# A change to a kernel

A Trainium2 kernel in raw Bass. Each change is traced through the code before it is run; then its result is given, and at the end why.

## The inputs

From the reference program:

~~~python
kernel_name = 'mk_prb_d1_jaxref_r8_0ba156'
~~~

The reference program's inputs, by name, type and shape:

~~~text
L0_attn_X: float32 [2, 1024, 256]
L0_attn_W_in: float32 [256, 768]
L0_attn_b_in: float32 [768]
L0_attn_W_out: float32 [256, 256]
L0_attn_b_out: float32 [256]
L0_attn_gamma: float32 [256]
L0_attn_beta: float32 [256]
L0_ffn_gate_w: float32 [16, 256]
L0_ffn_w_gate: float32 [16, 256, 176]
L0_ffn_w_up: float32 [16, 256, 176]
L0_ffn_w_down: float32 [16, 176, 256]
L0_ffn_sw_gate: float32 [256, 352]
L0_ffn_sw_up: float32 [256, 352]
L0_ffn_sw_down: float32 [352, 256]
~~~

## The kernel

This version passes the check below. Parts that the changes do not touch are left out, as marked.

~~~python
from contextlib import ExitStack
import concourse.bass as bass
from concourse import mybir
P = 128
TOKENS, D, BATCH = 2048, 256, 2
TILES = TOKENS // P
G = 4
GROUPS = TILES // G
TILES_B = TILES // BATCH
DC = D // P
ROT = D // 2
HALF = ROT // 2
E, TOP, CAP = 16, 4, 128
# ... lines 14 to 19 stand in the diff
IS = 352
SC = [P, P, IS - 2 * P]
ROW = D + E
SLOT_A, SLOT_B = 8, 16
# ... lines 24 to 27 left out
RANK_OFF = 64 - 15 / 32
# ... lines 29 to 36 stand in the diff
        ("D", 3, 0), ("D", 3, 1))
KEYS = ((), (0,), (1, 2), (3, 4), (5,), (6,), (7,), (8, 9), (10, 11), (12,), (13,), (14,), (15,), (), (), ())
SUMS = {9: 0, 14: 1}
M_BANK = ((5, 5), (4, 0))
# ... lines 41 to 51 left out
AX = mybir.AxisListType
C_ID = 0
# ... lines 54 to 59 left out
C_ALL = C_SPARE + 1
# ... lines 61 to 63 left out
H_IB = H_EXP + E
# ... lines 65 to 71 stand in the diff
            return ctx.enter_context(nc.sbuf_tensor(name, shape, dt))
        def sem(name):
            return ctx.enter_context(nc.semaphore(name))
        def sems(name, n):
            return [sem(f"{name}{i}") for i in range(n)]
        rows = nc.dram_tensor("rows", (TOKENS + CAP, ROW), F32, kind="Internal").ap()
        ysum = nc.dram_tensor("ysum", (TOKENS + CAP, D), F32, kind="Internal").ap()
        cst, hst = sb("cst", [P, C_ALL]), sb("hst", [P, H_ALL], F16)
        ident = cst[:, C_ID:C_ID + P]
# ... lines 81 to 98 stand in the diff
        k_all = yin = x_all
        xn_all = sb("xn_all", [P, TILES, XW])
# ... lines 101 to 108 left out
        zero = acc[:, :, :].rearrange("p b n -> p (b n)")[:, 0:ROW]
        cs, acol = sb("cs", [P, BATCH, 4]), sb("acol", [P, BATCH, DC])
        mx, left = sb("mx", [P, TILES, TOP + 8]), sb("left", [P, TILES, E])
        mask16 = sb("mask16", [P, TILES, E], F16)
        ex, em, wd = sb("ex", [P, TILES, E]), sb("em", [P, 3 * G, E]), sb("wd", [P, TILES, E])
        zsum, esum, einv = sb("zsum", [P, TILES]), sb("esum", [P, TILES]), sb("einv", [P, TILES])
# ... lines 115 to 117 left out
        one_junk = sb("one_junk", [P, 1])
        slot_e, idx = sb("slot_e", [P, E]), sb("idx", [P, E], I32)
        xg, eo = sb("xg", [P, G, ROW]), sb("eo", [P, G, D])
# ... lines 121 to 127 stand in the diff
        hot = home_b[:, :].bitcast(F16).rearrange("p (k n) -> p k n", k=2)
        n_a, n_b = G * SLOT_A * E, G * SLOT_B * E
        oa = hot[:, :, 0:n_a].rearrange("p k (t n) -> p k t n", t=G)
# ... lines 131 to 142 stand in the diff
            return ap.bitcast(F32)
# ... lines 144 to 158 stand in the diff
            sem(n) for n in ("mx_done", "left_done", "mask_done", "exs_done", "exp_done"))
        rank_done, ra_done, rb_done, hot_done, oat_done, oat_pool, table_done = (
            sem(n) for n in ("rank_done", "ra_done", "rb_done", "hot_done", "oat_done", "oat_pool", "table_done"))
        wd_chain, wd_done, tb_chain, spread_done, slot_done, idx_done = (
            sem(n) for n in ("wd_chain", "wd_done", "tb_chain", "spread_done", "slot_done", "idx_done"))
        xt_e, xgt_done, gu_done, silu_done, mid_done, d_done, eo_done, scat_done = (
            sem(n) for n in ("xt_e", "xgt_done", "gu_done", "silu_done", "mid_done", "d_done", "eo_done", "scat_done"))
        sh_done, sg_done, sm_done, hi_m, lo_m, dn_done, kept = (
            sem(n) for n in ("sh_done", "sg_done", "sm_done", "hi_m", "lo_m", "dn_done", "kept"))
        vsq_done, ksq_done, wp_done, w_done, prod_done, tab_done, acc_done = (
            sem(n) for n in ("vsq_done", "ksq_done", "wp_done", "w_done", "prod_done", "tab_done", "acc_done"))
        red_done, cs_done, comb_done, acol_done, aw_done, m_done, m_hi, m_lo = (
# ... lines 171 to 177 left out
        rows_v = rows.rearrange("(t p) d -> p t d", p=P)
        ysum_v = ysum.rearrange("(t p) d -> p t d", p=P)
        w_v = w_in.rearrange("(c p) n -> p c n", p=P)
# ... lines 181 to 184 left out
        def los_of(t):
            return t + 1 if t < 2 else 2 + t // 2
# ... lines 187 to 192 left out
        def _(sp):
# ... lines 194 to 201 left out
            def load_expert(e):
                j = e % G
                sp.dma_start(wgu[:, j, :, :], w_gu[e, :, :].rearrange("(c p) n -> p c n", p=P)).then_inc(ew_in[j], 16)
                sp.dma_start(wdn[:, j, 0, :], w_dn[e, 0:P, :]).then_inc(ew_in[j], 16)
                sp.dma_start(wdn[0:I2, j, 1, :], w_dn[e, P:I, :]).then_inc(ew_in[j], 16)
# ... lines 207 to 245 stand in the diff
                load_expert(e)
            sp.wait_ge(acc_done, TILES)
            sp.wait_ge(scat_done, 16 * E)
            for g in (2, 3, 0, 1):
                sp.dma_start(yin[:, g * G:(g + 1) * G, :], ysum_v[:, g * G:(g + 1) * G, :]).then_inc(y_in[g], 16)
            for t in range(0, 2 * G, 2):
                sp.wait_ge(ot_dve, min(t + 2, 5))
                if t >= G:
                    sp.wait_ge(ot_pool, (9, 11)[t // 2 - 2])
                sp.dma_start(out_v[:, t:t + 2, :], sh[:, t:t + 2, :]).then_inc(out_sent[t // 2], 16)
            for sent in out_sent:
# ... lines 257 to 262 stand in the diff
            pool.memset(minus_row[:, :], 0.0).then_inc(ones_set, 1)
            pool.memset(one_row[:, :], 1.0).then_inc(ones_set, 1)
            pool.memset(one_col[:, :], 1.0).then_inc(ones_set, 1)
            pool.memset(mx[:, :, 0:TOP], NO_LOGIT).then_inc(ones_set, 1)
            pool.memset(expo[:, :, 0], 0.5).then_inc(ones_set, 1)
# ... lines 268 to 273 stand in the diff
                pool.wait_ge(rr_done, k + 1)
                nc.gpsimd.tensor_tensor(vv[:, a:b], mv[:, a:b, 1], rr[:, a:b], ALU.mult).then_inc(v2_pool, 1)
                nc.gpsimd.tensor_scalar(nm[:, a:b], mv[:, a:b, 0], -1.0, 0.0, ALU.mult, ALU.add).then_inc(v2_pool, 1)
# ... lines 277 to 297 left out
            def tokens_half(g):
                pool.wait_ge(hot_done, 2 * g + 1)
                pool.wait_ge(table_done, g - 1)
# ... lines 301 to 310 stand in the diff
                pool.wait_ge(wq_done, 2)
                pool.wait_ge(bqc_done, 1)
                nc.gpsimd.tensor_copy(wqt[:, :, 0], bqc[:, :]).then_inc(wq_done, 1)
# ... lines 314 to 324 left out
            def weights(k):
                a, b = G * k, G * k + G
                pool.wait_ge(vsq_done, b)
                pool.wait_ge(ksq_done, b)
                nc.gpsimd.tensor_tensor(wprod[:, a:b], nrm[:, a:b, 0], nrm[:, a:b, 1], ALU.mult).then_inc(wp_done, 1)
                pool.wait_ge(wp_done, k + 1)
# ... lines 331 to 342 stand in the diff
                if e + 3 < E:
# ... lines 344 to 349 stand in the diff
                nc.gpsimd.tensor_tensor(sh[:, t, :], sh[:, t, :], yin[:, t, :], ALU.add).then_inc(ot_pool, 1)
# ... lines 351 to 358 left out
                add_y(t)
# ... lines 360 to 366 stand in the diff
            nc.scalar.activation(one_junk[:, :], one_col[:, :], ACT.Exp).then_inc(table_set, 1)
            def weights_hi(k, cs_, n, after):
                act.wait_ge(wf_done, after)
# ... lines 370 to 380 left out
            def keep_keys(i):
                act.wait_ge(k_done, i + 1)
                nc.scalar.activation(k_all[:, i, :], bank[4 + i % 2][:, 0:D], ACT.Copy).then_inc(k_kept, 1)
# ... lines 384 to 393 left out
            def square(t, keys):
                if t >= 2:
                    act.wait_ge(ksq_done if keys else vsq_done, t - 1)
                if keys:
# ... lines 398 to 403 stand in the diff
            hi_one(1)
            for t in range(TILES):
# ... lines 406 to 415 left out
                for i in KEY_STEPS[t] if t != 2 else ():
# ... lines 417 to 436 stand in the diff
                g, c = q // 3, q % 3
                n, k = SC[c], q % 2
                if q >= 2:
                    act.wait_ge(sm_done, q - 1)
                act.wait_ge(sh_done, q + 1)
                nc.scalar.activation(sg[0:n, k, :], bank[pair][0:n, :], ACT.Silu).then_inc(sg_done, 1)
# ... lines 443 to 454 left out
            def silu(e):
# ... lines 456 to 459 left out
                nc.scalar.activation(sil[:, k, 0, :], bank[k][:, 0:P], ACT.Silu).then_inc(silu_done, 1)
                nc.scalar.activation(sil[0:I2, k, 1, :], bank[k][0:I2, 2 * P:3 * P], ACT.Silu).then_inc(silu_done, 1)
            def weigh(e):
                j = e % G
                if e >= G:
                    act.wait_ge(scat_done, 16 * (e - G + 1))
                act.wait_ge(d_done, e + 1)
                nc.scalar.activation(eo[:, j, :], bank[5][:, 0:D], ACT.Copy, scale=xg[:, j, D + e:D + e + 1]).then_inc(eo_done, 1)
            def scaled_out(b):
                act.wait_ge(acol_done, 2 * b + 2)
                act.wait_ge(mix_in, 32)
                for c in range(DC):
                    nc.scalar.activation(aw[:, b, c, :], wo[:, c, :], ACT.Copy, scale=acol[:, b, c:c + 1]).then_inc(aw_done, 1)
# ... lines 473 to 478 stand in the diff
            shared(0, 0)
# ... lines 480 to 486 left out
            for e in range(E):
                last = FILL[e - 1] if e else ("S", 0, 1)
# ... lines 489 to 515 left out
        def _(dve):
# ... lines 517 to 570 left out
            def one_hots(g):
# ... lines 572 to 583 left out
                nc.vector.tensor_tensor(oa[:, k, :, :].rearrange("p t (a e) -> p t a e", e=E), ra[:, :, :].unsqueeze(2).to_broadcast([P, G, SLOT_A, E]),
                                        iota_a.unsqueeze(1).to_broadcast([P, G, SLOT_A, E]), ALU.is_equal).then_inc(hot_done, 1)
# ... lines 586 to 594 stand in the diff
                dve.wait_ge(wd_chain, 5 * k + 1)
                nc.vector.tensor_reduce(esum[:, a:b], em[:, 0:n, :], axis=AX.X, op=ALU.add).then_inc(wd_chain, 1)
                dve.wait_ge(wd_chain, 5 * k + 3)
                nc.vector.scalar_tensor_tensor(esum[:, a:b], zsum[:, a:b], 1e-20, esum[:, a:b], ALU.mult, ALU.add).then_inc(wd_chain, 1)
                dve.wait_ge(wd_chain, 5 * k + 4)
                nc.vector.reciprocal(einv[:, a:b], esum[:, a:b]).then_inc(wd_chain, 1)
                dve.wait_ge(wd_chain, 5 * k + 5)
                nc.vector.tensor_tensor(wd[:, a:b, :], em[:, 0:n, :], einv[:, a:b].unsqueeze(2).to_broadcast([P, n, E]), ALU.mult).then_inc(wd_done, 1)
            def fold(c, cols, row):
                n = cols.stop - cols.start
# ... lines 605 to 628 stand in the diff
                nc.vector.tensor_tensor(wkvr_s[:, c, 1, 0:VR], wf[:, c, 0:VR], f(wkvr_s[:, c, 0, 0:VR]), ALU.subtract).then_inc(wlo_done, 1)
# ... lines 630 to 638 stand in the diff
                if t % 2 == 0 and t // 2 + 1 < TILES // 2:
                    lo_pair(t // 2 + 1)
                if t == 0:
                    dve.wait_ge(whi_done, 3)
                    nc.vector.tensor_tensor(wkvr_s[:, :, 1, VR:VRK], wf[:, :, VR:VRK], f(wkvr_s[:, :, 0, VR:VRK]), ALU.subtract).then_inc(klo_done, 1)
                if t == 3:
# ... lines 645 to 666 stand in the diff
            dve.wait_ge(tb_chain, 1)
            nc.vector.tensor_reduce(tb[:, :], diag[:, :, :], axis=AX.X, op=ALU.add).then_inc(tb_chain, 1)
            dve.wait_ge(tb_chain, 2)
            nc.vector.tensor_tensor(spread[:, :, :], tb[:, :].unsqueeze(1).to_broadcast([P, SLOT_A, SLOT_B]),
                                    cst[:, C_ASEL:C_ASEL + SLOT_A].unsqueeze(2).to_broadcast([P, SLOT_A, SLOT_B]), ALU.mult).then_inc(spread_done, 1)
            dve.wait_ge(slot_done, 1)
# ... lines 673 to 678 stand in the diff
# ... lines 679 to 685 left out
            def keep(n):
# ... lines 687 to 690 left out
                nc.vector.tensor_tensor(sh[:, pair, :], sh[:, pair, :], bank[unit_bank(n)][:, :].rearrange("p (j n) -> p j n", j=2), ALU.add).then_inc(kept, 1)
            def gated(e):
# ... lines 693 to 698 stand in the diff
# ... lines 699 to 724 left out
            def columns(b):
# ... lines 726 to 734 stand in the diff
            dve.wait_ge(pads_saved, 32)
            dve.wait_ge(zero_set, 2)
# ... lines 737 to 742 stand in the diff
                    columns(SUMS[e - 1])
                if e - 2 in SUMS:
# ... lines 745 to 750 left out
                if q is not None:
# ... lines 752 to 763 stand in the diff
# ... lines 764 to 791 left out
# ... lines 792 to 800 stand in the diff
                for c in range(DC):
                    nc.tensor.matmul(dst, shift[:, c, :], wi[:, c, cols], start=c == 0, stop=False)
# ... lines 803 to 815 stand in the diff
                    if c == 0:
                        pe.wait_ge(pow_done, 2)
                    last = nc.tensor.transpose(bank[t][:, c * P:(c + 1) * P], xn_all[:, t, c * P:(c + 1) * P], ident)
                last.then_inc(t_done, 1)
            def turn_pair(u):
                pe.wait_ge(norm_done, 2 * u)
                pe.wait_ge(lo_done, 1 if u == 1 else u)
                for j in range(2):
                    for c in range(DC):
                        last = nc.tensor.transpose(bank[(u + 1) % 2][:, (j * DC + c) * P:(j * DC + c + 1) * P], xn_all[:, 2 * u + j, c * P:(c + 1) * P], ident)
# ... lines 826 to 836 left out
            def keys(i):
                if i == 0:
                    pe.wait_ge(klo_done, 1)
                if i >= 2:
                    pe.wait_ge(k_kept, i - 1)
                for c in range(DC):
                    last = mm3(bank[4 + i % 2][:, 0:D], xt_all[:, i, 0, c, :], xt_all[:, i, 1, c, :], wkvr_s[:, c, 0, VR:VRK], wkvr_s[:, c, 1, VR:VRK],
                               c == 0, c == DC - 1)
                last.then_inc(k_done, 1)
# ... lines 846 to 860 left out
            def table(g):
                pe.wait_ge(hot_done, 2 * g + 2)
                for j in range(G):
# ... lines 864 to 870 left out
                    last = nc.tensor.matmul(bank[6][:, 0:E * SLOT_B], oat[:, g % 2, j, :], ob[:, g % 2, j, :], start=t == 0, stop=t == TILES - 1)
# ... lines 872 to 874 left out
# ... lines 875 to 880 stand in the diff
# ... lines 881 to 897 left out
            def shared_half(q, pair, k):
                g, c = q // 3, q % 3
                n = SC[c]
                for d in range(DC):
                    xr = xt_all[:, g * G:(g + 1) * G, :, d, :]
                    cols = slice(k * IS + c * P, k * IS + c * P + n)
                    last = mm3(bank[pair + k][0:n, :].rearrange("p (t n) -> p t n", n=P), sw_s[:, d, 0, cols], sw_s[:, d, 1, cols],
                               xr[:, :, 0, :], xr[:, :, 1, :], d == 0, d == DC - 1)
                return last
            def shared(q, pair):
                shared_half(q, pair, 0)
                shared_half(q, pair, 1).then_inc(sh_done, 1)
# ... lines 910 to 930 left out
            def turn_rows(e):
                pe.wait_ge(gath[e % G], 16 * (e // G + 1))
                if e == 0:
                    pe.wait_ge(k_kept, TILES)
                else:
                    pe.wait_ge(xgt_done, e)
                for c in range(DC):
                    last = nc.tensor.transpose(bank[4][:, c * P:(c + 1) * P], xg[:, e % G, c * P:(c + 1) * P], ident)
                last.then_inc(xt_e, 1)
            def gate_up(e):
# ... lines 941 to 945 left out
                for q, (lo_, n) in enumerate(((0, P), (P, P), (2 * P, UP2 + I2))):
                    for c in range(DC):
                        last = nc.tensor.matmul(bank[k][0:n, q * P:(q + 1) * P], wgu[:, j, c, lo_:lo_ + n], xgt[:, k, c, :], start=c == 0, stop=c == DC - 1)
                last.then_inc(gu_done, 1)
            def down(e):
# ... lines 951 to 954 left out
# ... lines 955 to 961 stand in the diff
                for q in range(4):
                    last = nc.tensor.matmul(bank[4][:, q:q + 1], acc[:, b, q * P:(q + 1) * P], one_col[:, :], start=True, stop=True)
# ... lines 964 to 970 left out
            def mixing(b, c):
                pe.wait_ge(aw_done, DC * (b + 1))
                pe.wait_ge(wq_done, 3)
                if b == 0:
# ... lines 975 to 983 stand in the diff
# ... lines 984 to 987 left out
# ... lines 988 to 1010 stand in the diff
# ... lines 1011 to 1053 left out
def kernel(L0_attn_X, L0_attn_W_in, L0_attn_b_in, L0_attn_W_out, L0_attn_b_out, L0_attn_gamma, L0_attn_beta,
# ... lines 1055 to 1058 left out
    order = np.concatenate([np.arange(0, ROT, 2), np.arange(1, ROT, 2), np.arange(ROT, D)])
# ... lines 1060 to 1066 stand in the diff
    sw = np.concatenate([np.asarray(L0_ffn_sw_gate), np.asarray(L0_ffn_sw_up)], axis=1)
    gamma, beta = np.asarray(L0_attn_gamma)[turned], np.asarray(L0_attn_beta)[turned]
# ... lines 1069 to 1072 left out
    trig = np.concatenate([cos, -cos, -sin, -sin], axis=1).astype(np.float32)
    p = np.arange(P)
    same = (p[:, None] % HALF) == (p[None, :] % HALF)
    consts = np.zeros((P, C_ALL), np.float32)
# ... lines 1077 to 1083 left out
    halfs = np.zeros((P, H_ALL), np.float16)
    halfs[:, H_TRI:H_TRI + P] = (p[:, None] < p[None, :]) / 16 - 64 * np.eye(P)
    halfs[:, H_ONE:H_ONE + P] = 1 / 16
    halfs[:, H_EXP:H_EXP + E] = (p[:, None] % E) == np.arange(E)[None, :]
    halfs[:, H_IB:H_IB + SLOT_B * E] = np.repeat(np.arange(SLOT_B) / 16 - 15 / 32, E)[None, :]
# ... lines 1089 to 1098 stand in the diff
    nc = bacc.Bacc("TRN2", target_bir_lowering=False, num_devices=1)
# ... lines 1100 to 1108 left out
~~~

## The check

Each version is built for the chip and then run in the instruction-level simulator with its race detector on. The run must end, and the outputs must be finite and agree with the reference within bounds. A version can fail by a data race, a semaphore race, a deadlock, NaN or inf, wrong values, a read of memory that it has not written, or a refusal by the build. The simulator fills memory that was never written with NaN and refuses most reads of bytes that still belong to an earlier tile.

## Change 1, to the kernel above

~~~diff
--- before.py
+++ after.py
@@ -14,6 +14,7 @@
 I = 176
 I2 = I - P
 UP2 = 64
+IP = 96
 GU = 2 * P + UP2 + I2
 VR = D + E
 VRK = VR + D
@@ -29,8 +30,8 @@
 ROUND = 12582912.0
 LOADS = ((0, 2), (2, 4), (4, 8), (8, 12), (12, 16))
 ROOTS = ((0, 2), (2, 4), (4, 6), (6, 8), (8, 12), (12, 16))
-KEY_STEPS = ((),) * 2 + ((0,), ()) + tuple((t - 3,) for t in range(4, TILES))
-KEYS_IN = 13
+KEY_STEPS = ((), (), (0,), (), (1,), (), (2,), (), (3,), (4,), (), (5,), (6,), (), (), (7,))
+KEYS_IN = 8
 CHOSEN, NO_LOGIT = -3e38, 3e38
 FILL = (("S", 0, 2), ("D", 0, 0), ("D", 0, 1), ("S", 1, 0), ("S", 1, 1), ("S", 1, 2), ("D", 1, 0), ("D", 1, 1),
         ("S", 2, 0), ("S", 2, 1), ("S", 2, 2), ("D", 2, 0), ("D", 2, 1), ("S", 3, 0), ("S", 3, 1), ("S", 3, 2),
@@ -65,7 +66,7 @@
 H_IA = H_IB + SLOT_B * E
 H_OFF = H_IA + SLOT_A * E
 H_ALL = H_OFF + 1
-def layer(nc, x, w_in, bias, b_out, wq_t, w_out, gb, gam_row, w_gu, w_dn, sw_gu, sw_last, sw_d, trig, consts, halfs, out):
+def layer(nc, x, w_in, bias, b_out, wq_t, w_out, gb, gam_row, bet_row, w_gu, w_dn, sw_gu, sw_last, sw_d, trig, consts, halfs, out):
     ctx = ExitStack()
     with ctx:
         def sb(name, shape, dt=F32):
@@ -81,18 +82,17 @@
         tri16, one16, exp16 = hst[:, H_TRI:H_TRI + P], hst[:, H_ONE:H_ONE + P], hst[:, H_EXP:H_EXP + E]
         iota_b = hst[:, H_IB:H_IB + SLOT_B * E].rearrange("p (b e) -> p b e", e=E)
         iota_a = hst[:, H_IA:H_IA + SLOT_A * E].rearrange("p (a e) -> p a e", e=E)
-        gb_cols = sb("gb_cols", [P, 2 * DC])
-        gam, bet = gb_cols[:, 0:DC], gb_cols[:, DC:2 * DC]
+        gb_cols = sb("gb_cols", [P, 3 * DC])
+        gam, bet, bq = gb_cols[:, 0:DC], gb_cols[:, DC:2 * DC], gb_cols[:, 2 * DC:3 * DC]
         bout_row = sb("bout_row", [1, D])
         one_col, expo = sb("one_col", [P, 1]), sb("expo", [P, G, 2])
         one_row, minus_row = sb("one_row", [1, P]), sb("minus_row", [1, P])
         last_gam, shift = sb("last_gam", [P, P]), sb("shift", [P, DC, P])
-        r_last = sb("r_last", [P, E])
         wkvr_s = sb("wkvr_s", [P, DC, 2, VRK], F32R)
         sw_s = sb("sw_s", [P, DC, 2, 2 * IS], F32R)
         swd_s = sb("swd_s", [P, 3, 2, D], F32R)
         wqt, wo, aw = sb("wqt", [P, DC, D]), sb("wo", [P, DC, D]), sb("aw", [P, BATCH, DC, D])
-        bqc = sb("bqc", [P, DC])
+        bqc, bqs = sb("bqc", [P, DC]), sb("bqs", [P, DC])
         trg = sb("trg", [P, TILES_B, D])
         wgu, wdn = sb("wgu", [P, G, DC, GU]), sb("wdn", [P, G, 2, D])
         x_all = sb("x_all", [P, TILES, D])
@@ -121,7 +121,7 @@
         xgt, sil, mid = sb("xgt", [P, 2, DC, P]), sb("sil", [P, 2, 2, P]), sb("mid", [P, 2, 2, P])
         smid_s = sb("smid_s", [P, 3, 2, G * P], F32R)
         home_a, home_b = sb("home_a", [P, 4 * G * P]), sb("home_b", [P, 8 * D])
-        wi = home_a[:, 0:DC * (VRK + D)].rearrange("p (c n) -> p c n", c=DC)
+        wi = home_a[:, 0:DC * VRK].rearrange("p (c n) -> p c n", c=DC)
         sg = home_a[:, 0:2 * G * P].rearrange("p (k n) -> p k n", k=2)
         smid = home_a[:, 2 * G * P:4 * G * P].rearrange("p (k n) -> p k n", k=2)
         wf = home_b[:, 0:DC * VRK].rearrange("p (c n) -> p c n", c=DC)
@@ -131,12 +131,15 @@
         oat = hot[:, :, n_a:2 * n_a].rearrange("p k (t n) -> p k t n", t=G)
         ob = hot[:, :, 2 * n_a:2 * n_a + n_b].rearrange("p k (t n) -> p k t n", t=G)
         ph = home_b[:, :].rearrange("p (j n) -> p j n", j=4)
-        w_flat = wgu[:, :, :, :].rearrange("p j c n -> p (j c n)")
-        sw = w_flat[:, 0:4 * IS].rearrange("p (c n) -> p c n", c=DC)
-        sw_b = w_flat[:, 4 * IS:6 * IS]
-        swd = w_flat[:, 6 * IS:6 * IS + 3 * D].rearrange("p (c n) -> p c n", c=3)
-        gam_b = eo[:, G - 1, :]
-        bin_row = eo[:, :, :].rearrange("p j n -> p (j n)")[0:1, 0:3 * D]
+        t_flat, a_flat = trg[:, :, :].rearrange("p t n -> p (t n)"), aw[:, :, :, :].rearrange("p b c n -> p (b c n)")
+        sw = t_flat[:, 0:4 * IS].rearrange("p (c h n) -> p c h n", c=DC, h=2)
+        swd = t_flat[:, 4 * IS:4 * IS + 2 * D].rearrange("p (c n) -> p c n", c=2)
+        sw_b = a_flat[:, 0:2 * IS].rearrange("p (h n) -> p h n", h=2)
+        swd_2 = a_flat[:, 2 * IS:2 * IS + D]
+        sw_v = sw_s[:, :, :, :].rearrange("p c k (h n) -> p c k h n", h=2)
+        gam_b, bet_b = eo[:, G - 1, :], eo[:, G - 2, :]
+        bin_row = eo[:, :, :].rearrange("p j n -> p (j n)")[0:1, 0:2 * D]
+        warm = sil[:, :, :, :].rearrange("p k h n -> p (k h n)")[:, 0:2 * P]
         m_s = wkvr_s[:, :, :, :].rearrange("p c h n -> p (c h n)")[:, 0:BATCH * DC * 2 * D].rearrange("p (b c h n) -> p b c h n", b=BATCH, c=DC, h=2)
         bank = [ctx.enter_context(nc.psum_tensor(f"bank{i}", [P, 512], F32)) for i in range(8)]
         def f(ap):
@@ -144,15 +147,17 @@
         x_in = sems("x_in", len(LOADS))
         id_in, cst_in, gb_in, vr_in, kq_in, sw_in, gr_in, mix_in, trg_in = (
             sem(n) for n in ("id_in", "cst_in", "gb_in", "vr_in", "kq_in", "sw_in", "gr_in", "mix_in", "trg_in"))
+        tails_set = sem("tails_set")
         zero_set, ones_set, table_set, pads_saved, ysum_set, xn_saved, wd_saved = (
             sem(n) for n in ("zero_set", "ones_set", "table_set", "pads_saved", "ysum_set", "xn_saved", "wd_saved"))
         ew_in, gath = sems("ew_in", G), sems("gath", G)
         bn_done, ag_done, ve_done, rr_done, vv_done, v2_done, v2_pool, pow_done, first_done, norm_done = (
             sem(n) for n in ("bn_done", "ag_done", "ve_done", "rr_done", "vv_done", "v2_done", "v2_pool", "pow_done", "first_done", "norm_done"))
-        bias_in, rl_in = sem("bias_in"), sem("rl_in")
+        bias_in, wd_pool, mb_done = sem("bias_in"), sem("wd_pool"), sem("mb_done")
+        sh_chain, warm_set = sem("sh_chain"), sem("warm_set")
         gl_done, sv_done, wf_done, whi_done, wlo_done, klo_done, bq_done, bqc_done, wq_done = (
             sem(n) for n in ("gl_done", "sv_done", "wf_done", "whi_done", "wlo_done", "klo_done", "bq_done", "bqc_done", "wq_done"))
-        swf_done, sw_hi, sw_lo = sem("swf_done"), sem("sw_hi"), sem("sw_lo")
+        swf_done, sw_hi, sw_lo, swd_hi, swd_lo = (sem(n) for n in ("swf_done", "sw_hi", "sw_lo", "swd_hi", "swd_lo"))
         t_done, hi_done, lo_done, vr_done, v_kept, k_done, k_kept = (
             sem(n) for n in ("t_done", "hi_done", "lo_done", "vr_done", "v_kept", "k_done", "k_kept"))
         mx_done, left_done, mask_done, exs_done, exp_done = (
@@ -207,39 +212,42 @@
             load_x(0)
             sp.dma_start(wi[:, :, 0:VR], w_v[:, :, 0:VR]).then_inc(vr_in, 16)
             load_x(1)
-            sp.dma_start(wi[:, :, VR:VRK + D], w_v[:, :, VR:VRK + D]).then_inc(kq_in, 16)
+            sp.dma_start(wi[:, :, VR:VRK], w_v[:, :, VR:VRK]).then_inc(kq_in, 16)
             load_x(2)
             load_x(3)
             sp.dma_start(cst[:, P:C_ALL], consts[:, P:C_ALL]).then_inc(cst_in, 16)
             sp.dma_start(hst[:, :], halfs).then_inc(cst_in, 16)
             load_x(4)
-            sp.dma_start(sw[:, :, :], sw_gu.rearrange("(c p) n -> p c n", p=P)).then_inc(sw_in, 16)
-            sp.dma_start(sw_b[:, :], sw_last.partition_broadcast(P)).then_inc(sw_in, 16)
-            sp.dma_start(swd[:, 0:2, :], sw_d[0:2 * P, :].rearrange("(c p) n -> p c n", p=P)).then_inc(sw_in, 16)
-            sp.dma_start(swd[0:SC[2], 2, :], sw_d[2 * P:IS, :]).then_inc(sw_in, 16)
+            sp.dma_start(t_flat[:, 0:4 * IS].rearrange("p (c n) -> p c n", c=DC), sw_gu.rearrange("(c p) n -> p c n", p=P)).then_inc(sw_in, 16)
+            sp.dma_start(a_flat[:, 0:2 * IS], sw_last.partition_broadcast(P)).then_inc(sw_in, 16)
+            sp.dma_start(swd[:, :, :], sw_d[0:2 * P, :].rearrange("(c p) n -> p c n", p=P)).then_inc(sw_in, 16)
+            sp.dma_start(swd_2[0:SC[2], :], sw_d[2 * P:IS, :]).then_inc(sw_in, 16)
             sp.dma_start(wqt[:, :, :], wq_t.rearrange("(c p) n -> p c n", p=P)).then_inc(gr_in, 16)
             sp.dma_start(gam_b, gam_row.partition_broadcast(P)).then_inc(gr_in, 16)
+            sp.dma_start(bet_b, bet_row.partition_broadcast(P)).then_inc(gr_in, 16)
             save_xn(0)
             sp.dma_start(ysum[0:TOKENS, :], x_rows).then_inc(ysum_set, 16)
             sp.wait_ge(zero_set, 1)
             sp.dma_start(rows[TOKENS:TOKENS + CAP, :], zero).then_inc(pads_saved, 16)
             sp.dma_start(ysum[TOKENS:TOKENS + CAP, :], zero[:, 0:D]).then_inc(pads_saved, 16)
             save_xn(1)
-            sp.dma_start(trg[:, :, :], trig.rearrange("(t p) c -> p t c", p=P)).then_inc(trg_in, 16)
+            sp.wait_ge(tails_set, 2)
+            load_expert(0)
+            load_expert(1)
             sp.dma_start(wo[:, :, :], w_out.rearrange("(c p) n -> p c n", p=P)).then_inc(mix_in, 16)
             sp.dma_start(bout_row[:, :], b_out).then_inc(mix_in, 16)
             save_xn(2)
             save_xn(3)
-            sp.wait_ge(wd_done, 1)
-            sp.dma_start(rows_v[:, 0:3 * G, D:ROW], wd[:, 0:3 * G, :]).then_inc(wd_saved, 16)
-            sp.wait_ge(sw_lo, 4)
-            sp.wait_ge(sw_hi, 4)
-            load_expert(0)
-            load_expert(1)
-            sp.wait_ge(wd_done, 2)
-            sp.dma_start(rows_v[:, 3 * G:TILES, D:ROW], wd[:, 3 * G:TILES, :]).then_inc(wd_saved, 16)
             load_expert(2)
             load_expert(3)
+            sp.wait_ge(wd_pool, 1)
+            sp.dma_start(rows_v[:, 0:3 * G, D:ROW], wd[:, 0:3 * G, :]).then_inc(wd_saved, 16)
+            sp.wait_ge(wd_done, 1)
+            sp.dma_start(rows_v[:, 3 * G:TILES, D:ROW], wd[:, 3 * G:TILES, :]).then_inc(wd_saved, 16)
+            sp.wait_ge(sw_hi, 3)
+            sp.wait_ge(sw_lo, 3)
+            sp.wait_ge(swd_lo, 2)
+            sp.dma_start(trg[:, :, :], trig.rearrange("(t p) c -> p t c", p=P)).then_inc(trg_in, 16)
             for e in range(G, E):
                 sp.wait_ge(gu_done, e - G + 1)
                 sp.wait_ge(d_done, e - G + 1)
@@ -257,6 +265,7 @@
                 sp.wait_ge(sent, 16)
         @block.gpsimd
         def _(pool):
+            pool.memset(warm, 1.1875).then_inc(warm_set, 1)
             pool.memset(zero, 0.0).then_inc(zero_set, 1)
             pool.memset(last_gam[:, :], 0.0).then_inc(ones_set, 1)
             pool.memset(shift[:, :, :], 0.0).then_inc(ones_set, 1)
@@ -268,6 +277,8 @@
             pool.memset(expo[:, :, 1], -0.5).then_inc(ones_set, 1)
             pool.wait_ge(ones_set, 8)
             pool.memset(minus_row[:, 0:1], -1.0).then_inc(ones_set, 1)
+            pool.memset(mid[:, :, 1, :], 0.0).then_inc(tails_set, 1)
+            pool.memset(wdn[:, :, 1, :], 0.0).then_inc(tails_set, 1)
             pool.memset(acc[:, :, :].rearrange("p b n -> p (b n)")[:, ROW:], 0.0).then_inc(zero_set, 1)
             def spread_of(k):
                 a, b = ROOTS[k]
@@ -301,10 +312,29 @@
                 for j in (2, 3):
                     t = G * g + j
                     nc.gpsimd.tensor_scalar(oat[:, g % 2, j, :], oa[:, g % 2, j, :], cst[:, C_TOK + t:C_TOK + t + 1], 0.0, ALU.mult, ALU.add).then_inc(oat_pool, 1)
+            def shares(a, b):
+                n = b - a
+                pool.wait_ge(exp_done, 1)
+                pool.wait_ge(mask_done, b // G)
+                both = left[:, a:b, :].rearrange("p t (k n) -> p t k n", k=2)
+                nc.gpsimd.tensor_tensor(both[:, :, 0, :], ex[:, a:b, 0:8], ex[:, a:b, 8:16], ALU.add).then_inc(sh_chain, 1)
+                nc.gpsimd.tensor_tensor(em[:, 0:n, :], ex[:, a:b, :], mask16[:, a:b, :], ALU.mult).then_inc(sh_chain, 1)
+                pool.wait_ge(sh_chain, 2)
+                nc.gpsimd.tensor_tensor(both[:, :, 1, :], em[:, 0:n, 0:8], em[:, 0:n, 8:16], ALU.add).then_inc(sh_chain, 1)
+                for k, m in enumerate((4, 2, 1)):
+                    pool.wait_ge(sh_chain, 3 + k)
+                    nc.gpsimd.tensor_tensor(both[:, :, :, 0:m], both[:, :, :, 0:m], both[:, :, :, m:2 * m], ALU.add).then_inc(sh_chain, 1)
+                pool.wait_ge(sh_chain, 6)
+                nc.gpsimd.tensor_scalar(zsum[:, a:b], both[:, :, 0, 0], 1e-20, 0.0, ALU.mult, ALU.add).then_inc(sh_chain, 1)
+                pool.wait_ge(sh_chain, 7)
+                nc.gpsimd.tensor_tensor(esum[:, a:b], zsum[:, a:b], both[:, :, 1, 0], ALU.add).then_inc(sh_chain, 1)
+                pool.wait_ge(sh_chain, 8)
+                nc.gpsimd.tensor_tensor(wd[:, a:b, :], em[:, 0:n, :], esum[:, a:b].unsqueeze(2).to_broadcast([P, n, E]), ALU.divide).then_inc(wd_pool, 1)
+            shares(0, 3 * G)
             tokens_half(2)
             tokens_half(3)
             def query_weights():
-                pool.wait_ge(gr_in, 32)
+                pool.wait_ge(bq_done, 1)
                 nc.gpsimd.tensor_tensor(wqt[:, :, :], wqt[:, :, :], gam_b.unsqueeze(1).to_broadcast([P, DC, D]), ALU.mult).then_inc(wq_done, 1)
                 pool.wait_ge(wq_done, 1)
                 nc.gpsimd.tensor_tensor(wqt[:, :, 1:D], wqt[:, :, 1:D], wqt[:, :, 0:1].to_broadcast([P, DC, D - 1]), ALU.subtract).then_inc(wq_done, 1)
@@ -331,12 +361,11 @@
                 nc.gpsimd.tensor_tensor(wtok[:, a:b], wprod[:, a:b], expo[:, :, 1], ALU.pow).then_inc(w_done, 1)
             pool.wait_ge(xn_saved, 16 * GROUPS)
             pool.wait_ge(pads_saved, 32)
+            pool.wait_ge(ysum_set, 16)
+            pool.wait_ge(wd_saved, 32)
             pool.wait_ge(idx_done, 1)
-            pool.wait_ge(wd_saved, 32)
             for e in range(3):
                 gather(e)
-            query_weights()
-            pool.wait_ge(ysum_set, 16)
             for e in range(E):
                 if e in WEIGHTS:
                     weights(WEIGHTS[e])
@@ -344,6 +373,8 @@
                     gather(e + 3)
                 if e:
                     scatter(e - 1)
+                if e == 2:
+                    query_weights()
             scatter(E - 1)
             def add_y(t):
                 pool.wait_ge(y_in[t // G], 16)
@@ -360,7 +391,6 @@
         @block.scalar
         def _(act):
             act.dma_start(gb_cols[:, :], gb).then_inc(gb_in, 16)
-            act.dma_start(r_last[:, :], w_in[0, D:VR].partition_broadcast(P)).then_inc(rl_in, 16)
             act.dma_start(bin_row, bias).then_inc(bias_in, 16)
             act.dma_start(cst[:, 0:P], consts[:, 0:P]).then_inc(id_in, 16)
             act.wait_ge(ones_set, 8)
@@ -398,6 +428,10 @@
                     nc.scalar.activation(junk[:, t % 2, :], k_all[:, t, :], ACT.Square, accum_out=nrm[:, t, 0:1]).then_inc(ksq_done, 1)
                 else:
                     nc.scalar.activation(junk[:, 2 + t % 2, :], vr_all[:, t, 0:D], ACT.Square, accum_out=nrm[:, t, 1:2]).then_inc(vsq_done, 1)
+            def shared_weights_hi(c):
+                act.wait_ge(swf_done, c + 1)
+                cols = slice(c * P, c * P + SC[c])
+                nc.scalar.activation(sw_v[:, :, 0, :, cols], sw[:, :, :, cols], ACT.Copy).then_inc(sw_hi, 1)
             weights_hi(0, 1, slice(0, VR), 2)
             hi_one(0)
             weights_hi(1, 0, slice(0, VR), 3)
@@ -417,20 +451,20 @@
                     keep_keys(i)
                 if t in (7, 11):
                     tokens_of((t - 7) // 4)
-                if t == 9:
-                    act.wait_ge(sw_in, 64)
-                    nc.scalar.activation(swd_s[:, 0:2, 0, :], swd[:, 0:2, :], ACT.Copy).then_inc(sw_hi, 1)
-                    nc.scalar.activation(swd_s[0:SC[2], 2, 0, :], swd[0:SC[2], 2, :], ACT.Copy).then_inc(sw_hi, 1)
-                if t in (5, 8):
-                    c = (t - 5) // 3
-                    act.wait_ge(swf_done, c + 1)
-                    nc.scalar.activation(sw_s[:, c, 0, :], sw[:, c, :], ACT.Copy).then_inc(sw_hi, 1)
+                if t == 5:
+                    shared_weights_hi(0)
                 if t == 12:
                     exps(0, 3 * G, 0)
-            keep_keys(KEYS_IN)
+            for i in range(KEYS_IN, KEYS_IN + 3):
+                keep_keys(i)
             tokens_of(3)
-            for i in range(KEYS_IN + 1, TILES):
+            for i in range(KEYS_IN + 3, TILES):
                 keep_keys(i)
+            shared_weights_hi(1)
+            shared_weights_hi(2)
+            act.wait_ge(sw_in, 64)
+            nc.scalar.activation(swd_s[:, 0:2, 0, :], swd[:, :, :], ACT.Copy).then_inc(swd_hi, 1)
+            nc.scalar.activation(swd_s[0:SC[2], 2, 0, :], swd_2[0:SC[2], :], ACT.Copy).then_inc(swd_hi, 1)
             act.wait_ge(table_set, 1)
             nc.scalar.activation(one_junk[:, :], one_col[:, :], ACT.Silu).then_inc(table_set, 1)
             def shared(q, pair):
@@ -473,6 +507,8 @@
             def mix_hi(b, c):
                 act.wait_ge(k_done, TILES)
                 act.wait_ge(m_done, b * DC + c + 1)
+                if c == 0:
+                    act.wait_ge(mb_done, b + 1)
                 nc.scalar.activation(m_s[:, b, c, 0, :], bank[M_BANK[b][c]][:, 0:D], ACT.Copy).then_inc(m_hi, 1)
             for t in range(2):
                 square(t, False)
@@ -586,9 +622,10 @@
                 dve.wait_ge(rb_done, g + 1)
                 nc.vector.tensor_tensor(ob[:, k, :, :].rearrange("p t (b e) -> p t b e", e=E), rb[:, :, :].unsqueeze(2).to_broadcast([P, G, SLOT_B, E]),
                                         iota_b.unsqueeze(1).to_broadcast([P, G, SLOT_B, E]), ALU.is_equal).then_inc(hot_done, 1)
-            def weights(a, b, k):
-                n = b - a
-                dve.wait_ge(exp_done, k + 1)
+            def weights(a, b):
+                n, k = b - a, 0
+                dve.wait_ge(wd_pool, 1)
+                dve.wait_ge(exp_done, 2)
                 dve.wait_ge(mask_done, b // G)
                 nc.vector.tensor_tensor(em[:, 0:n, :], ex[:, a:b, :], mask16[:, a:b, :], ALU.mult).then_inc(wd_chain, 1)
                 nc.vector.tensor_reduce(zsum[:, a:b], ex[:, a:b, :], axis=AX.X, op=ALU.add).then_inc(wd_chain, 1)
@@ -605,24 +642,34 @@
                 nc.vector.scalar_tensor_tensor(wf[:, c, cols], wi[:, c, cols], gam[:, c:c + 1], row[:, 0:n], ALU.mult, ALU.subtract).then_inc(wf_done, 1)
             def shared_fold(c):
                 dve.wait_ge(sw_in, 64)
-                nc.vector.tensor_tensor(sw[:, c, :], sw[:, c, :], sw_b[:, :], ALU.subtract).then_inc(swf_done, 1)
+                cols = slice(c * P, c * P + SC[c])
+                nc.vector.tensor_tensor(sw[:, :, :, cols], sw[:, :, :, cols], sw_b[:, :, cols].unsqueeze(1).to_broadcast([P, DC, 2, SC[c]]),
+                                        ALU.subtract).then_inc(swf_done, 1)
             def shared_rest(c):
                 dve.wait_ge(sw_hi, c + 1)
-                nc.vector.tensor_tensor(sw_s[:, c, 1, :], sw[:, c, :], f(sw_s[:, c, 0, :]), ALU.subtract).then_inc(sw_lo, 1)
+                cols = slice(c * P, c * P + SC[c])
+                nc.vector.tensor_tensor(sw_v[:, :, 1, :, cols], sw[:, :, :, cols], f(sw_v[:, :, 0, :, cols]), ALU.subtract).then_inc(sw_lo, 1)
             def down_rest():
-                dve.wait_ge(sw_hi, 4)
-                nc.vector.tensor_tensor(swd_s[:, 0:2, 1, :], swd[:, 0:2, :], f(swd_s[:, 0:2, 0, :]), ALU.subtract).then_inc(sw_lo, 1)
-                nc.vector.tensor_tensor(swd_s[0:SC[2], 2, 1, :], swd[0:SC[2], 2, :], f(swd_s[0:SC[2], 2, 0, :]), ALU.subtract).then_inc(sw_lo, 1)
+                dve.wait_ge(swd_hi, 2)
+                nc.vector.tensor_tensor(swd_s[:, 0:2, 1, :], swd[:, :, :], f(swd_s[:, 0:2, 0, :]), ALU.subtract).then_inc(swd_lo, 1)
+                nc.vector.tensor_tensor(swd_s[0:SC[2], 2, 1, :], swd_2[0:SC[2], :], f(swd_s[0:SC[2], 2, 0, :]), ALU.subtract).then_inc(swd_lo, 1)
+            def query_bias():
+                dve.wait_ge(gr_in, 48)
+                pq = ph[:, 3, :].rearrange("p (c n) -> p c n", c=DC)
+                nc.vector.tensor_tensor(pq, wqt[:, :, :], bet_b.unsqueeze(1).to_broadcast([P, DC, D]), ALU.mult).then_inc(bq_done, 1)
+                dve.wait_ge(bq_done, 1)
+                nc.vector.tensor_reduce(bqs[:, :], pq, axis=AX.X, op=ALU.add).then_inc(bq_done, 1)
+                dve.wait_ge(bq_done, 2)
+                nc.vector.tensor_tensor(bqc[:, :], bqs[:, :], bq, ALU.add).then_inc(bqc_done, 1)
             stats(0, 2)
             first_tiles()
             stats(2, 4)
             dve.wait_ge(gb_in, 16)
-            dve.wait_ge(rl_in, 16)
             dve.wait_ge(vr_in, 16)
-            nc.vector.tensor_tensor(wf[:, :, D:VR], wi[:, :, D:VR], r_last[:, :].unsqueeze(1).to_broadcast([P, DC, E]), ALU.subtract).then_inc(wf_done, 1)
-            dve.wait_ge(sv_done, 1)
+            dve.wait_ge(sv_done, 2)
+            nc.vector.tensor_tensor(wf[:, :, D:VR], wi[:, :, D:VR], bank[7][:, 0:E].unsqueeze(1).to_broadcast([P, DC, E]), ALU.subtract).then_inc(wf_done, 1)
             fold(1, slice(0, D), bank[5])
-            dve.wait_ge(sv_done, 2)
+            dve.wait_ge(sv_done, 3)
             fold(0, slice(0, D), bank[6])
             for k, c in enumerate((1, 0)):
                 dve.wait_ge(whi_done, k + 1)
@@ -630,9 +677,9 @@
                 lo_one(k)
             stats(4, 6)
             dve.wait_ge(kq_in, 16)
-            dve.wait_ge(sv_done, 3)
+            dve.wait_ge(sv_done, 4)
             fold(1, slice(VR, VRK), bank[4])
-            dve.wait_ge(sv_done, 4)
+            dve.wait_ge(sv_done, 5)
             fold(0, slice(VR, VRK), bank[5])
             for t in range(TILES):
                 largest(t)
@@ -645,22 +692,16 @@
                     dve.wait_ge(cst_in, 32)
                 if t < 5:
                     stats(6 + 2 * t, 8 + 2 * t)
-                if t in (4, 7):
-                    shared_fold((t - 4) // 3)
-                if t in (7, 10):
-                    shared_rest((t - 7) // 3)
-                if t == 11:
-                    down_rest()
+                if t == 4:
+                    shared_fold(0)
+                if t == 7:
+                    shared_rest(0)
                 if t in (6, 10, 14):
                     one_hots((t - 6) // 4)
                 if t % G == G - 1:
                     choose(t // G)
-                if t == 13:
-                    weights(0, 3 * G, 0)
-            weights(3 * G, TILES, 1)
+            weights(3 * G, TILES)
             one_hots(3)
-            dve.wait_ge(bq_done, 1)
-            nc.vector.tensor_copy(bqc[:, :], bank[1][:, 0:DC]).then_inc(bqc_done, 1)
             dve.wait_ge(table_done, GROUPS)
             nc.vector.tensor_tensor(diag[:, :, :], bank[6][:, 0:E * SLOT_B].rearrange("p (b e) -> p b e", e=E),
                                     cst[:, C_EXP:C_EXP + E].unsqueeze(1).to_broadcast([P, SLOT_B, E]), ALU.mult).then_inc(tb_chain, 1)
@@ -673,6 +714,10 @@
             nc.vector.tensor_scalar(slot_e[:, :], bank[6][:, 256:256 + E], 0.0, cst[:, C_SPARE:C_SPARE + 1], ALU.is_equal, ALU.mult).then_inc(tb_chain, 1)
             dve.wait_ge(tb_chain, 3)
             nc.vector.scalar_tensor_tensor(idx[:, :], bank[6][:, 256:256 + E], -1.0, slot_e[:, :], ALU.add, ALU.add).then_inc(idx_done, 1)
+            for c in (1, 2):
+                shared_fold(c)
+            for c in (1, 2):
+                shared_rest(c)
             def shared_mid(q, pair):
                 n, k = SC[q % 3], q % 2
                 if q >= 2:
@@ -693,6 +738,8 @@
                 k = e % 2
                 if e >= 2:
                     dve.wait_ge(d_done, e - 1)
+                else:
+                    dve.wait_ge(tails_set, 2)
                 dve.wait_ge(silu_done, 2 * e + 2)
                 nc.vector.tensor_tensor(mid[:, k, 0, :], sil[:, k, 0, :], bank[k][:, P:2 * P], ALU.mult).then_inc(mid_done, 1)
                 nc.vector.tensor_tensor(mid[0:I2, k, 1, :], sil[0:I2, k, 1, :], bank[k][UP2:UP2 + I2, 2 * P:3 * P], ALU.mult).then_inc(mid_done, 1)
@@ -726,9 +773,15 @@
                 dve.wait_ge(comb_done, b + 1)
                 nc.vector.tensor_scalar(acol[:, b, 0:1], bank[5][:, 4:5], 0.5, None, ALU.add).then_inc(acol_done, 1)
                 nc.vector.tensor_scalar(acol[:, b, 1:2], cs[:, b, 1:2], 0.5, 0.5, ALU.mult, ALU.add).then_inc(acol_done, 1)
+            def add_bout(b):
+                dve.wait_ge(mix_in, 32)
+                dve.wait_ge(m_done, b * DC + 1)
+                row = bank[M_BANK[b][0]][0:1, 0:D]
+                nc.vector.tensor_tensor(row, row, bout_row[:, :], ALU.add).then_inc(mb_done, 1)
             def mix_lo(b, c):
                 dve.wait_ge(m_hi, b * DC + c + 1)
                 nc.vector.tensor_tensor(m_s[:, b, c, 1, :], bank[M_BANK[b][c]][:, 0:D], f(m_s[:, b, c, 0, :]), ALU.subtract).then_inc(m_lo, 1)
+            down_rest()
             shared_mid(0, 0)
             shared_lo(0)
             dve.wait_ge(table_done, GROUPS)
@@ -737,6 +790,8 @@
             for e in range(E):
                 last = FILL[e - 1] if e else ("S", 0, 1)
                 q = 3 * last[1] + last[2] if last[0] == "S" else None
+                if e - 2 in SUMS:
+                    add_bout(SUMS[e - 2])
                 if q is None:
                     keep(e - 1)
                 if e - 1 in SUMS:
@@ -752,12 +807,15 @@
                     shared_lo(q)
                 if e in SUMS:
                     sums(SUMS[e])
+                if e == 0:
+                    query_bias()
                 for i in KEYS[e]:
                     products(i)
                 for i in KEYS[e - 1] if e else ():
                     accumulate(i)
                 for i in KEYS[e]:
                     rotate(i)
+            add_bout(1)
             shared_mid(11, unit_bank(E - 1))
             nc.vector.reciprocal(s2[:, :], xn_all[:, :, INV]).then_inc(s2_done, 1)
             dve.wait_ge(s2_done, 1)
@@ -792,9 +850,9 @@
             mix(3 * G + 3)
         @block.tensor
         def _(pe):
-            pe.wait_ge(zero_set, 1)
+            pe.wait_ge(warm_set, 1)
             for _ in range(WARM_UP):
-                nc.tensor.matmul(bank[7][:, 0:ROW], zero[:, 0:P], zero, start=True, stop=True)
+                nc.tensor.matmul(bank[0][:, 0:2 * P], warm[:, 0:P], warm, start=True, stop=True)
             def last_row(dst, cols):
                 return nc.tensor.matmul(dst, last_gam[:, :], wi[:, 0, cols], start=True, stop=True)
             def last_row_and_bias(k, dst, cols):
@@ -803,13 +861,6 @@
                 if k == 0:
                     pe.wait_ge(bias_in, 16)
                 nc.tensor.matmul(dst, minus_row[:, :], bin_row[:, k * D:(k + 1) * D], start=False, stop=True).then_inc(sv_done, 1)
-            def query_bias():
-                for c in range(DC):
-                    dst = bank[1][:, c:c + 1]
-                    for k in range(DC):
-                        nc.tensor.matmul(dst, wi[:, k, VRK + c * P:VRK + (c + 1) * P], bet[:, k:k + 1], start=k == 0, stop=False)
-                    last = nc.tensor.matmul(dst, bin_row[:, 2 * D + c * P:2 * D + (c + 1) * P], one_row[0:1, 0:1], start=False, stop=True)
-                last.then_inc(bq_done, 1)
             def turn_one(t):
                 pe.wait_ge(first_done, t + 1)
                 for c in (1, 0):
@@ -875,6 +926,7 @@
             pe.wait_ge(gl_done, 3)
             pe.wait_ge(vr_in, 16)
             last_row(bank[5][:, 0:D], slice(0, D)).then_inc(sv_done, 1)
+            nc.tensor.matmul(bank[7][:, 0:E], one_row[:, :], wi[0:1, 0, D:VR], start=True, stop=True).then_inc(sv_done, 1)
             last_row_and_bias(0, bank[6][:, 0:D], slice(0, D))
             pe.wait_ge(id_in, 16)
             turn_one(0)
@@ -955,7 +1007,7 @@
                 else:
                     pe.wait_ge(eo_done, e)
                 nc.tensor.matmul(bank[5][:, 0:D], mid[:, k, 0, :], wdn[:, j, 0, :], start=True, stop=False)
-                nc.tensor.matmul(bank[5][:, 0:D], mid[0:I2, k, 1, :], wdn[0:I2, j, 1, :], start=False, stop=True).then_inc(d_done, 1)
+                nc.tensor.matmul(bank[5][:, 0:D], mid[0:IP, k, 1, :], wdn[0:IP, j, 1, :], start=False, stop=True).then_inc(d_done, 1)
             def reduce_tokens(b, e):
                 pe.wait_ge(acc_done, TILES_B * (b + 1))
                 pe.wait_ge(xgt_done, e + 2)
@@ -975,9 +1027,7 @@
                     pe.wait_ge(eo_done, 10 + c)
                 dst = bank[M_BANK[b][c]][:, 0:D]
                 for k in range(DC):
-                    last = nc.tensor.matmul(dst, wqt[:, k, c * P:(c + 1) * P], aw[:, b, k, :], start=k == 0, stop=k == DC - 1 and c > 0)
-                if c == 0:
-                    last = nc.tensor.matmul(dst, ident[0:1, :], bout_row[:, :], start=False, stop=True)
+                    last = nc.tensor.matmul(dst, wqt[:, k, c * P:(c + 1) * P], aw[:, b, k, :], start=k == 0, stop=k == DC - 1)
                 last.then_inc(m_done, 1)
             def mixed(t):
                 b, dst = t // TILES_B, bank[MIX_BANK[t]][:, 0:D]
@@ -988,23 +1038,27 @@
                 for d in range(DC):
                     last = mm3(dst, xt_all[:, t, 0, d, :], xt_all[:, t, 1, d, :], m_s[:, b, d, 0, :], m_s[:, b, d, 1, :], d == 0, d == DC - 1)
                 last.then_inc(att_done, 1)
+            keys(KEYS_IN)
+            keys(KEYS_IN + 1)
             table(2)
             rank(3)
-            keys(KEYS_IN)
-            pe.wait_ge(lo_done, los_of(TILES - 1))
-            query_bias()
+            keys(KEYS_IN + 2)
+            keys(KEYS_IN + 3)
             table(3)
-            for i in range(KEYS_IN + 1, TILES):
-                keys(i)
-            pe.wait_ge(sw_lo, 4)
-            shared_half(0, 0, 0)
-            pe.wait_ge(bqc_done, 1)
+            keys(KEYS_IN + 4)
+            keys(KEYS_IN + 5)
             pe.wait_ge(spread_done, 1)
             nc.tensor.matmul(bank[6][:, 256:256 + E], spread[:, :, :].rearrange("p a b -> p (a b)"), exp16, start=True, stop=True).then_inc(slot_done, 1)
-            shared_half(0, 0, 1).then_inc(sh_done, 1)
+            keys(KEYS_IN + 6)
+            keys(KEYS_IN + 7)
+            pe.wait_ge(sw_lo, 1)
+            pe.wait_ge(lo_done, los_of(TILES - 1))
+            shared(0, 0)
+            turn_rows(0)
             pe.wait_ge(v_kept, TILES)
+            pe.wait_ge(sw_lo, 2)
             shared(1, 2)
-            turn_rows(0)
+            pe.wait_ge(sw_lo, 3)
             for e in range(E):
                 if e == 0:
                     pe.wait_ge(sm_done, 1)
@@ -1060,7 +1114,7 @@
     turned = np.roll(np.arange(D), 1)
     w_in, b_in = np.asarray(L0_attn_W_in), np.asarray(L0_attn_b_in)
     q_cols, k_cols, v_cols = (order + k * D for k in range(3))
-    w_vrkq = np.concatenate([w_in[:, v_cols], np.asarray(L0_ffn_gate_w).T, w_in[:, k_cols], w_in[:, q_cols]], axis=1)
+    w_vrk = np.concatenate([w_in[:, v_cols], np.asarray(L0_ffn_gate_w).T, w_in[:, k_cols]], axis=1)
     w_gate, w_up = np.asarray(L0_ffn_w_gate), np.asarray(L0_ffn_w_up)
     gap = np.zeros((E, D, UP2 - I2), np.float32)
     w_gu = np.concatenate([w_gate[:, :, :P], w_up[:, :, :P], w_gate[:, :, P:], gap, w_up[:, :, P:]], axis=2)
@@ -1089,10 +1143,10 @@
     halfs[:, H_IA:H_IA + SLOT_A * E] = np.repeat(np.arange(SLOT_A), E)[None, :]
     halfs[:, H_OFF] = 16 * RANK_OFF
     ins = {
-        "x": L0_attn_X, "w_in": w_vrkq[turned, :],
-        "bias": np.concatenate([b_in[v_cols], b_in[k_cols], b_in[q_cols]])[None, :], "b_out": np.asarray(L0_attn_b_out)[None, :],
+        "x": L0_attn_X, "w_in": w_vrk[turned, :],
+        "bias": np.concatenate([b_in[v_cols], b_in[k_cols]])[None, :], "b_out": np.asarray(L0_attn_b_out)[None, :],
         "wq_t": w_in[turned, :][:, q_cols].T, "w_out": np.asarray(L0_attn_W_out)[order, :],
-        "gb": np.concatenate([a.reshape(DC, P).T for a in (gamma, beta)], axis=1), "gam_row": gamma,
+        "gb": np.concatenate([a.reshape(DC, P).T for a in (gamma, beta, b_in[q_cols])], axis=1), "gam_row": gamma, "bet_row": beta,
         "w_gu": w_gu, "w_dn": L0_ffn_w_down,
         "sw_gu": sw[turned, :], "sw_last": sw[D - 1, :], "sw_d": L0_ffn_sw_down, "trig": trig, "consts": consts, "halfs": halfs,
     }
~~~

### Trace

**Step 1. Hunks in order.**
- Constants: `IP = 96`; `KEY_STEPS` holds 8 keys; `KEYS_IN = 8`.
- `gb_cols` grows to 3·DC; `r_last` goes; `bqs` arrives; `wi` loses its query columns.
- Aliases: `sw`, `swd` in `trg`; `sw_b`, `swd_2` in `aw`; `gam_b = eo[:, 3]`, `bet_b = eo[:, 2]`; `bin_row` in eo 0 and 1; `warm` in `sil`.
- New semaphores: `tails_set`, `wd_pool`, `mb_done`, `sh_chain`, `warm_set`, `swd_hi`, `swd_lo`.
- SP: loads reordered; `trg` loads late.
- Pool: memsets of `warm`, `mid`, `wdn`; `shares`; `query_weights` moves into the expert loop after `scatter(1)`.
- ACT: column-chunk splits of the shared weights; `mb_done` wait.
- DVE: `query_bias`, `add_bout`, folds moved, `weights` reduced to the last group.
- PE: warm-up on bank 0, router row in bank 7, 96-row `down`, reordered keys and shared work.
- Host: operands rearranged to match.

**Step 2. Alias sizes.** `trg` holds 8·256 = 2048 floats; 4·352 + 512 = 1920 fit. `aw` holds 1024; 704 + 256 = 960 fit. `bin_row` ends at eo element 512, exactly where `bet_b` begins. The folded view has three free dimensions (c, h, n), and `c*(2*IS)+h*IS+n` matches the loaded rows.

**Step 3. Warm-up.** Does `silu(0)` overwrite `warm` under a matmul? PE waits `warm_set` 1, reads `warm`, and only later raises `gu_done`. The Trainium skill, on the tensor engine, says matmuls complete in program order, so `gu_done` closes this. Bank 0 is next written by PE itself.

**Step 4. `sv_done`.** PE increments: bank 5 → 1, bank 7 router row → 2, bank 6 → 3, then the key pair → 4 and 5. DVE waits are 2, 3, 4, 5. The router row is `one_row` times `wi[0:1, 0, D:VR]`, the same values as the removed broadcast. `wf_done` counts stay 1, 2, 3, matching `weights_hi(..., 2)` and `(..., 3)`. `one_row` is set under `ones_set`; the line that gives `gl_done` is left out.

**Step 5. `down` with 96 rows.** Rows 48 to 95 of `mid` and `wdn` need values. Both get zeros with `tails_set` 1 and 2. `gated(0)` and `gated(1)` wait `tails_set` 2 before `mid_done`; SP waits 2 before `load_expert(0)`, which raises `ew_in`. Later writes touch rows 0 to 47 of the second chunks only, so the zeros stay.

**Step 6. `shares(0, 12)`.** `sh_chain`: sums and product reach 2, second half 3, three halvings 4, 5, 6, scale 7, add 8, divide after 8. Every dependent Pool operation waits. `em` is reused by DVE only after `wd_pool` 1. In DVE `weights`, k = 0 and the chain runs 1 to 5. `mask_done` 3 precedes the reuse of `left` for tiles 0 to 11. The Trainium skill does not say whether Pool takes a divide; nothing printed shows a refusal.

**Step 7. Late `trg`.** SP waits `sw_hi` 3, `sw_lo` 3, `swd_lo` 2. DVE raises `swd_lo` after `swd_hi` 2, so all readers of `sw` and `swd` are finished. None of these producers needs `trg_in`. `aw` is overwritten after `acol_done`, far later on DVE.

**Step 8. Keys.** Steps 2, 4, 6, 8, 9, 11, 12, 15 give keys 0 to 7. After the loop PE does 8, 9, table(2), rank(3), 10, 11, table(3). `keys(11)` waits `k_kept` 10; ACT keeps 8, 9, 10 before `tokens_of(3)`. No cycle arises. `keys(12)` needs 11 kept, which is already supplied.

**Step 9. `bet_b` lifetime.** Its reader is DVE `query_bias` at e = 0, with `dve.wait_ge(bq_done, 1)` after the product. `weigh(2)` writes eo[:, 2] after `d_done` 3, which follows DVE `gated(2)`, later in the DVE stream than that wait. Ordered. The scratch `ph[:, 3]` is used after `table_done` GROUPS, so the one-hots are dead.

**Step 10. `gam_b` lifetime.** Its reader is Pool: `tensor_tensor(wqt, wqt, gam_b...)` in `query_weights`, raising `wq_done`. Which write follows on eo[:, 3]? `weigh(3)`: j = 3, `if e >= G` is false, so its only wait is `act.wait_ge(d_done, 4)`. Does `d_done` 4 imply that the Pool read has ended?

Before the change Pool ran gathers 0, 1, 2, then `query_weights` (with waits on `wq_done`), then the loop, where e = 0 issued gather(3). `turn_rows(3)` waits `gath[3]`, so expert 3 followed the read.

Now the Pool order is gathers 0, 1, 2; e = 0: gather(3); e = 1: gather(4), scatter(0); e = 2: gather(5), scatter(1), `query_weights`. Gather(3) is issued two trips ahead of the read, so `gath[3]` proves nothing about it.

**Step 11. Other paths to `weigh(3)`.** `turn_rows(3)` waits `gath[3]` and `xgt_done`; `down(3)` waits `eo_done` 3 and its mid inputs; `silu` follows `gu_done`. `scat_done` first enters at `weigh(4)` with 16. PE's `wq_done` 3 wait is in `mixing`, placed late, since its b = 0 form waits `eo_done` 10 + c. DVE key work could be tied to Pool through `w_done`: `accumulate(0)` comes in DVE trip 2, before `gated(3)`. That helps only if `WEIGHTS` puts group 0 at Pool trip 3 or later; that dictionary is left out. No printed line gives the order.

In time, Pool begins the read after scatter(1), which follows the second expert output, while ACT can reach `weigh(3)` two experts later. The values may well be right, yet the read and the write on eo[:, 3, :] are unordered.

**Step 12. `add_bout` and `wqt`.** `add_bout` at DVE trip 11 follows `sums(0)` at trip 9 and waits `m_done` 1; ACT waits `mb_done` for c = 0 and `mix_lo` waits `m_hi`. Row 0 matches the removed `ident[0:1, :]` product. The exact PE place of `mixing` is left out. `wqt` is overwritten by Pool after `bq_done` 1, so the bias product has read it.

**Step 13. Weighing.** Counts, shapes, aliases and zero tails hold. The moved `query_weights` leaves a write-after-read pair, Pool reading `gam_b` against ACT's `weigh(3)`, without its former ordering edge. The pair lacks a chain on every schedule unless the hidden `WEIGHTS` supplies one. A data race report is the forecast.

Verdict before the run: it fails with a data race (chance of passing: 27 in 100).

### Result

The version was refused by the build.

~~~text
AssertionError: tensor_tensor on nc.gpsimd: divide with in0 dt.float32, in1 dt.float32 and out dt.float32 has no Pool-engine datapath: with a floating-point out the Pool engine runs only pow, or add, subtract and mult on floating-point inputs (neuron-cc: NCC_IBIR766 "the Pool engine only supports pow/add/subtract/mult for float TensorTensor", or NCC_IXCG966 / NCC_IXCG083 when in0 is a 32- or 64-bit integer); use nc.vector.tensor_tensor
  line 1160, in kernel: layer(nc, *args)
  line 266, in layer: @block.gpsimd
  line 333, in _: shares(0, 3 * G)
  line 332, in shares: nc.gpsimd.tensor_tensor(wd[:, a:b, :], em[:, 0:n, :], esum[:, a:b].unsqueeze(2).to_broadcast([P, n, E]), ALU.divide).then_inc(wd_pool, 1)
~~~

## Trying a fix

The message refuses `ALU.divide` in `shares`, reached from `shares(0, 3 * G)`: all three operands are float32, and with a floating-point output the Pool engine takes only pow, add, subtract and mult. Change 1 added this line; step 6 let it through. It is the only printed divide. The repair has to supply 1 / `esum` on Pool. Its pow with a tensor exponent is already in use, `expo[:, :, 1]` holds -0.5, and the Pool wait on `ones_set` 8 covers that memset. Pow, square, then multiply keeps the work on Pool; DVE uses only columns 12 to 15 of `einv`. The patch also closes the gap of steps 10 and 11, likely real since `WEIGHTS` is left out: `weigh(3)` overwrites `gam_b` with no wait for Pool's read, which raises `wq_done` to 1.

~~~diff
--- before.py
+++ after.py
@@ -330,5 +330,9 @@
                 nc.gpsimd.tensor_tensor(esum[:, a:b], zsum[:, a:b], both[:, :, 1, 0], ALU.add).then_inc(sh_chain, 1)
                 pool.wait_ge(sh_chain, 8)
-                nc.gpsimd.tensor_tensor(wd[:, a:b, :], em[:, 0:n, :], esum[:, a:b].unsqueeze(2).to_broadcast([P, n, E]), ALU.divide).then_inc(wd_pool, 1)
+                nc.gpsimd.tensor_tensor(einv[:, a:b], esum[:, a:b], expo[:, 0:1, 1].to_broadcast([P, n]), ALU.pow).then_inc(sh_chain, 1)
+                pool.wait_ge(sh_chain, 9)
+                nc.gpsimd.tensor_tensor(einv[:, a:b], einv[:, a:b], einv[:, a:b], ALU.mult).then_inc(sh_chain, 1)
+                pool.wait_ge(sh_chain, 10)
+                nc.gpsimd.tensor_tensor(wd[:, a:b, :], em[:, 0:n, :], einv[:, a:b].unsqueeze(2).to_broadcast([P, n, E]), ALU.mult).then_inc(wd_pool, 1)
             shares(0, 3 * G)
             tokens_half(2)
@@ -498,4 +502,6 @@
                 if e >= G:
                     act.wait_ge(scat_done, 16 * (e - G + 1))
+                if e == G - 1:
+                    act.wait_ge(wq_done, 1)
                 act.wait_ge(d_done, e + 1)
                 nc.scalar.activation(eo[:, j, :], bank[5][:, 0:D], ACT.Copy, scale=xg[:, j, D + e:D + e + 1]).then_inc(eo_done, 1)
~~~

Only pow and mult remain, each behind its `sh_chain` count of 8, 9 or 10, and no new memory is needed. The squared root may differ from a division in the last bits. The `wq_done` wait cannot close a cycle: Pool reaches it after `scatter(1)`, which needs only earlier outputs, and `query_bias` runs in DVE trip 0. The main risk is a second fault among the moved loads, aliases or left-out lines, because the refused build simulated nothing. Chance of passing: 62 in 100.

The patched version passed the check.

The run confirms that the build takes pow and mult here and that the check passes; the patched version was not run on a chip. The patch cures the refusal, giving up the single divide. "Only pow and mult remain" holds only for the three lines that replace the divide: `shares` also keeps its adds. Nor did the repair have to supply 1 / `esum` on Pool: before the change the Vector engine formed `einv` with `reciprocal` and then multiplied, and that part of the work could go back to it. The `weigh` hunk, never run alone, guesses at `WEIGHTS` and `scatter`; it makes ACT wait for Pool, perhaps needlessly. Calling `query_weights` before `gather(3)` would also put the read before `weigh(3)`, through `gath[3]` and `turn_rows(3)`; it was not run, and it also rests on the left-out lines of the DVE's trip 0, since Pool would then wait there for `bq_done` and `bqc_done`.

## Why change 1 failed

The deciding rule comes from the build's message: legality depends on the operation together with the engine and the operand types, so a floating-point divide cannot simply follow its data to Pool. Before the change these lines were safe because the share arithmetic ran on the Vector engine, which formed `einv` with `reciprocal` and then multiplied.

On a chip. The build refuses this version, so no program exists and nothing reaches a chip.

The trace in hindsight. Step 6 closed with "nothing printed shows a refusal" and so assumed that the operation was legal. The printed Pool `tensor_tensor` calls before the change use mult, add, subtract and pow, and `weights` on Pool forms an inverse root with `ALU.pow` and `expo`. That was a hint rather than proof of the rule. Step 13's forecast was wrong in kind: it named a data race, but the build refused the version before any race could be looked for.

Steps 10 and 11 named a possible second fault. Whether the failing version would have raced there was not tested: no run simulated it without the added wait, and the printed code does not settle it. The patched version has a direct edge from Pool's read to `weigh(3)`. Step 9's ordering for `bet_b` rests on the DVE loop calling `gated(2)` after `query_bias`, and the lines with that call are left out.

To carry over. When arithmetic moves from the Vector engine to Pool, check each ALU operation against what Pool accepts for those dtypes: by the message, a `tensor_tensor` with floating-point output takes only pow, or add, subtract and mult on floating-point inputs.
